# A change to a kernel

A Trainium2 kernel in raw Bass. Each change is traced through the code before it is run; then its result is given, and at the end why.

## The inputs

The reference program's inputs, by name, type and shape:

~~~text
x: float32 [12500, 256]
src: int32 [200000]
dst: int32 [200000]
L0_gnn_W_pre: float32 [256, 256]
L0_gnn_b_pre: float32 [256]
L0_gnn_W1: float32 [256, 256]
L0_gnn_b1: float32 [256]
L0_gnn_W2: float32 [256, 256]
L0_gnn_b2: float32 [256]
L0_gnn_W_post: float32 [256, 256]
L0_gnn_b_post: float32 [256]
L1_gnn_weight: float32 [256, 256]
L1_gnn_attn_l: float32 [4, 64]
L1_gnn_attn_r: float32 [4, 64]
~~~

## The kernel

This version passes the check below. Parts that the changes do not touch are left out, as marked.

~~~python
from contextlib import ExitStack
from math import ceil, sqrt
import numpy as np
import concourse.bass as bass
from concourse import mybir
ALU = mybir.AluOpType
ACT = mybir.ActivationFunctionType
AX = mybir.AxisListType
F32 = mybir.dt.float32
I32 = mybir.dt.int32
BF16 = mybir.dt.bfloat16
FP16 = mybir.dt.float16
# ... lines 13 to 16 left out
NT = 98
NP = NT * P
LAST = N - (NT - 1) * P
ET = 1563
PAD_DST = 16384
K = 19
TMAX = ET - K
RING = 47
TW = D + 1
XW = D + 4
GROUP = 7
# ... lines 28 to 37 left out
HW = 12
# ... lines 39 to 53 left out
RW = 3
# ... lines 55 to 59 left out
CUT0, QUAD0, PER, PART0 = 3, 8, 5, 87
STAGED = 61
assert 4 * NQ == ET + 1 and QUAD0 + NQ // PER + 1 <= PART0
# ... lines 63 to 99 left out
LB, UB = bounds()
# ... lines 101 to 103 left out
CONV = ((ET, K, LB, UB, 0), (ET2, K2, LB2, UB2, ET % RING))
# ... lines 105 to 118 left out
class Chain:
    def __init__(self, eng, sem):
        self.eng, self.sem, self.n = eng, sem, 0
    def did(self, ins):
        ins.then_inc(self.sem, 1)
# ... lines 124 to 126 left out
    def step(self, ins):
        self.did(ins)
# ... lines 129 to 131 left out
def views(c, nc):
# ... lines 133 to 145 left out
    big = sb("big", [P, RING * TW + 2 * K * P])
# ... lines 147 to 153 left out
    t.iota = sb("iota", [P, P])
# ... lines 155 to 166 left out
    t.win = sb("win", [P, 2, K])
# ... lines 168 to 176 left out
    t.S, _ = take(big, RING * TW, [2 * K, P])
# ... lines 178 to 213 left out
    assert o <= RING * TW + 2 * K * P, o
# ... lines 215 to 247 left out
    t.where, _ = take(work, o - 2 * (D + 8) - 3 * D, [2, NQ + 1], I32)
# ... lines 249 to 322 left out
    assert o <= RING * TW + K * P
    t.M, o = take(big, RING * TW + K * P, [4, BATCH * P])
    assert o <= RING * TW + 2 * K * P
# ... lines 326 to 336 left out
def semaphores(c, nc):
# ... lines 338 to 376 left out
    s.S = sem("S")
# ... lines 378 to 434 left out
    s.where = sem("where")
# ... lines 436 to 475 left out
def sp_begin(sp, t, s, a):
# ... lines 477 to 496 left out
    sp.dma_start(t.iota[:, :], bcast_rows(a.iota, P)).then_inc(s.bias, 16)
# ... lines 498 to 514 left out
def pool_begin(pool, ch, t, s):
    pool.iota(t.cbase, [[1, NPAIR]], base=-HOFF, channel_multiplier=0).then_inc(s.pool0, 1)
# ... lines 517 to 570 left out
def act_stats(act, ch, t, s, g):
# ... lines 572 to 576 left out
    for k in range(GROUP):
        ins = act.activation(t.junk[k], t.X[:, j0 + k, :], ACT.Identity, accum_out=total[:, k:k + 1])
    ch.step(ins)
    ch.step(act.activation(mean, total, ACT.Identity, scale=-1.0 / D))
    for k in range(GROUP):
        ins = act.activation(t.junk[k], t.X[:, j0 + k, :], ACT.Square, bias=mean[:, k:k + 1],
                             accum_out=square[:, k:k + 1])
    ch.did(ins)
# ... lines 585 to 623 left out
def dve_stats(v, t, s, g):
    v.wait_ge(s.x[g], 16)
    for j in range(g * GROUP, (g + 1) * GROUP):
        if j == NT - 1:
            v.wait_ge(s.x97, 16)
        ins = v.bn_stats(t.st[:, j, :], t.X[:, j, :])
    return ins
# ... lines 631 to 667 left out
    before = r * len(range(g % 6, NG, 6)) + g // 6
# ... lines 669 to 675 left out
def dve_table1(v, ch, t, s, r, g0, g1):
    for g in range(g0, g1):
        slot = table1_slot(v, s, g, r)
        for k in range(GROUP - (2 if g in NOT_POOL else 1), GROUP):
            ins = table1_rows(v, t, g * GROUP + k, slot + k, ch.step)
        ins.then_inc(s.tdve, 1)
# ... lines 682 to 689 left out
def act_table1(act, t, s, r):
# ... lines 691 to 696 left out
    for g in range(NG):
# ... lines 698 to 703 left out
        for k in range(GROUP - 2):
            j = j0 + k
            ins = act.activation(t.ring[:, slot + k, 0:D], t.X[:, j, :], ACT.Relu,
                                 bias=t.nb[:, j:j + 1], scale=t.sd[:, j:j + 1])
        ins.then_inc(s.tact, 1)
# ... lines 709 to 721 left out
def dve_begin(v, ch, t, s, ps):
# ... lines 723 to 738 left out
    for c in range(NOH):
# ... lines 740 to 745 left out
        for k in range(16):
            v.tensor_scalar(oh[:, k:k + 17:16, :], t.lob[:, :, a:b], float(k), None, ALU.is_equal)
        for k in range(HW):
            ins = v.tensor_scalar(oh[:, 32 + k:33 + k + HW:HW, :], t.hlb[:, :, a:b], float(k), None, ALU.is_equal)
        ins.then_inc(s.chunk, 1)
# ... lines 751 to 773 left out
    dve_stats(v, t, s, 11)
    dve_stats(v, t, s, 12)
    dve_table1(v, ch, t, s, 0, 8, 11)
    ch.step(dve_stats(v, t, s, 13))
    dve_variance(v, ch, t, *BATCHES[2])
    dve_scales(v, ch, t, s, 2, 0)
    dve_table1(v, ch, t, s, 0, 11, 12)
    v.wait_ge(s.wt, 16)
    v.tensor_copy(t.bpx[:, 0:P], t.bpre[:, 0:1].to_broadcast([P, P]))
    v.tensor_copy(t.bpx[:, P:2 * P], t.bpre[:, 1:2].to_broadcast([P, P])).then_inc(s.dve1, 1)
    wb = t.wb[:, :].rearrange("p (i t) -> p t i", t=2)
    ch.step(v.tensor_scalar(wb, t.dsti[0:1, :, 0:NT // 2], 4, None, ALU.logical_shift_right))
    v.tensor_scalar(t.row[0:1, 6, 0:NT], t.wb[:, :], 16.0, None, ALU.mult).then_inc(s.dve1, 1)
    v.tensor_copy(t.row[0:1, 7, 0:NT], t.wb[:, :])
    ch.did(v.memset(t.row[0:1, 1, 0:1], 0.0))
    dve_table1(v, ch, t, s, 0, 12, NG)
    dve_check(v, ch, t, s, ps)
def dve_check(v, ch, t, s, ps):
    v.wait_ge(s.pool0, DIFF)
    v.tensor_scalar(t.dstn, t.dstn, 0.0, None, ALU.max, ALU.add, accum_out=t.degs[:, NT:NT + 1])
    v.wait_ge(s.pool0, DSTF)
    v.wait_ge(s.pe0, WBR)
    ch.step(v.tensor_tensor(t.rel[:, :], t.dstf[:, 0:NT], ps.C[1][:, 0:NT], ALU.subtract))
    ch.step(v.tensor_scalar(t.over, t.rel[:, :], float(WIN), None, ALU.is_ge))
    v.tensor_reduce(t.degs[:, NT + 1:NT + 2], t.over, AX.X, ALU.add).then_inc(s.dve1, 1)
    cnt, R, b, q, one = (t.row[0:1, k, 0:NT] for k in range(5))
    R = t.row[0:1, 1, 0:NT + 1]
    ch.did(v.memset(one, 1.0))
    v.wait_ge(s.lbub, 16)
    v.wait_ge(s.pe0, COL)
    ch.did(v.tensor_copy(t.row[0:1, 5, 4:6], ps.Z[0:1, NT:NT + 2]))
    ch.step(v.tensor_copy(cnt, ps.Z[0:1, 0:NT]))
    ch.step(v.tensor_tensor_scan(R[:, 1:NT + 1], one, cnt, 0.0, ALU.mult, ALU.add))
    ch.step(v.tensor_copy(t.rowi[0:1, 0:NT], R[:, 0:NT]))
    ch.step(v.tensor_scalar(t.rowi[0:1, 0:NT], t.rowi[0:1, 0:NT], 7, None, ALU.logical_shift_right))
    ch.step(v.tensor_scalar(t.tj[:, :], t.rowi[0:1, 0:NT], TMAX, None, ALU.min))
    ch.step(v.tensor_copy(q, t.tj[:, :]))
    v.tensor_tensor(b, q, t.lbub[0:1, 0, :], ALU.is_ge)
    ch.step(v.tensor_tensor(cnt, q, t.lbub[0:1, 1, :], ALU.is_le))
    v.tensor_scalar(q, q, float(P), float(P * K), ALU.mult, ALU.add)
    ch.step(v.tensor_tensor(b, b, cnt, ALU.add))
    ch.step(v.tensor_tensor(q, R[:, 1:NT + 1], q, ALU.is_le))
    ch.step(v.tensor_scalar(cnt, t.row[0:1, 7, 0:NT], float(NWIN - 1), None, ALU.is_le))
    ch.step(v.tensor_tensor(b, b, q, ALU.add))
    ch.step(v.tensor_tensor(b, b, cnt, ALU.add))
    g = [t.row[0:1, 5, k:k + 1] for k in range(6)]
    ch.step(v.tensor_reduce(g[0], b, AX.X, ALU.add))
    ch.step(v.tensor_scalar(g[1], g[0], float(4 * NT), None, ALU.is_equal))
    ch.step(v.scalar_tensor_tensor(g[2], R[:, NT:NT + 1], float(E), g[1], ALU.is_equal, ALU.mult))
    ch.step(v.scalar_tensor_tensor(g[3], g[4], 0.0, g[2], ALU.is_equal, ALU.mult))
    ch.step(v.scalar_tensor_tensor(g[3], g[5], 0.0, g[3], ALU.is_equal, ALU.mult))
    v.tensor_copy(t.flag[:, :], g[3]).then_inc(s.flag, 1)
    ch.did(v.tensor_copy(t.ends[:, :], R))
def dve_heads(v, ch, t, s):
    v.wait_ge(s.heads, 48)
    for w in range(2):
        for k in range(2):
            ch.step(v.tensor_tensor(t.prodw, t.WG[:, k, 0:D], t.attn[:, w, :], ALU.mult))
            ch.step(v.tensor_reduce(t.WG[:, k, D + 4 * w:D + 4 * w + 4],
                                    t.prodw.rearrange("p (h d) -> p h d", h=4), AX.X, ALU.add))
def gather_wait(eng, s, u):
    eng.wait_ge(s.g[u % NSEM], 16 * (u // NSEM + 1))
def gather(pool, s, u, out, table, idx):
    if u >= NSEM:
        gather_wait(pool, s, u - NSEM)
    pool.indirect_dma_start(out, None, table, bass.IndirectOffsetOnAxis(idx, 0)).then_inc(s.g[u % NSEM], 16)
def pool_conv(pool, t, s, a, c):
    if c == 0:
        pool.wait_ge(s.src, 16)
        wait_table1(pool, s, 0)
    else:
        for b in range(2):
            pool.wait_ge(s.out[b], 16 * (RES0 // 2))
    table, w, idx = (a.T1, TW, t.srci) if c == 0 else (a.T2[0:RES0 * P, :], D, t.src2)
    done = 0
    for u in range(c * ET, (ET, ET + ET2)[c]):
        need = sum(1 for j in range(NT) if LB[j] <= u - RING) + sum(1 for j in range(NT) if LB2[j] <= u - ET - RING)
        if need > done:
            pool.wait_ge(s.agg, need)
            done = need
# ... lines 854 to 859 stand in the diff
        v.wait_ge(s.agg, i - 1)
    _, k, lb, ub, _ = CONV[i // NT]
    row, dst, code = ((t.tj, t.dstf, 0), (t.tj2, t.dst2, CODE))[i // NT]
# ... lines 863 to 871 stand in the diff
    v.wait_ge(s.self[b], 16 * (i // 2 + 1))
    if i >= 2:
        v.wait_ge(s.T, i - 1)
        v.wait_ge(s.U, i - 1)
    if fast:
        v.wait_ge(s.agg, i + 1)
        v.tensor_tensor(t.Y[:, b, 0:w], ps.A[b][:, 0:w], t.self[:, b, 0:w], ALU.add).then_inc(s.Y, 1)
    else:
        v.tensor_copy(t.Y[:, b, 0:w], t.self[:, b, 0:w]).then_inc(s.Y, 1)
def row_of_x(t, n, fast):
    return t.X[:, n if n < STAGED or not fast else NT - 2 + n % 2, :]
def dve_hidden(v, ch, t, s, ps, i, fast):
    j = i % NT
    b = i % 2
    dj = t.dinv[:, j:j + 1]
    v.wait_ge(s.Z, i + 1)
    if i < NT:
        v.wait_ge(s.Y, i + 1)
        if i >= 1:
            v.wait_ge(s.R, i)
        ch.step(v.scalar_tensor_tensor(t.U, t.bW[:, :], t.Y[:, b, D:TW], ps.Z[:, 0:D], ALU.mult, ALU.add))
        v.scalar_tensor_tensor(t.U, t.U, dj, t.b1[:, :], ALU.mult, ALU.add).then_inc(s.U, 1)
        if j < STAGED or not fast:
            ch.did(v.tensor_tensor(t.X[:, j, :], t.X[:, j, :], t.bp[:, :], ALU.add))
        return
    n = i - NT
    if n == 0:
        v.wait_ge(s.R, NT)
    else:
        v.wait_ge(s.T2, n)
    v.scalar_tensor_tensor(t.U, ps.Z[:, 0:D], dj, t.b2[:, :], ALU.mult, ALU.add).then_inc(s.U, 1)
def dve_norm(v, ch, t, s, ps, i, fast):
    if i < NT:
        return
    n = i - NT
    x = row_of_x(t, n, fast)
    if fast and n >= STAGED:
        v.wait_ge(s.xs[n % 2], 16 * len(range(STAGED + (n - STAGED) % 2, n + 1, 2)))
        ch.did(v.tensor_tensor(x, x, t.bp[:, :], ALU.add))
    v.wait_ge(s.Z2, n + 1)
    ch.sync()
    v.tensor_tensor(x, x, ps.Z2[:, 0:D], ALU.add).then_inc(s.X1, 1)
    v.wait_ge(s.X1, n + 1)
    ch.step(v.bn_stats(t.small[:, 0:6], x))
    ch.step(v.bn_aggr(t.small[:, 6:8], t.small[:, 0:6]))
    mean, ve, r, tmp, rs, nm = (t.small[:, k:k + 1] for k in (6, 8, 9, 10, 11, 12))
    v.tensor_scalar(ve, t.small[:, 7:8], EPS, None, ALU.add).then_inc(s.ve, 1)
    v.wait_ge(s.sdev, n + 1)
    ch.step(v.reciprocal(r, r))
    ch.step(v.scalar_tensor_tensor(tmp, r, ve, r, ALU.mult, ALU.mult))
    ch.step(v.tensor_scalar(tmp, tmp, -0.5, 1.5, ALU.mult, ALU.add))
    if n >= 1:
        v.wait_ge(s.H, n)
    ch.step(v.tensor_tensor(rs, r, tmp, ALU.mult))
    v.scalar_tensor_tensor(nm, mean, -1.0, rs, ALU.mult, ALU.mult).then_inc(s.rs, 1)
def act_sum(act, t, s, ps, i):
    act.wait_ge(s.T, i + 1)
    if i >= 2:
        act.wait_ge(s.Z, i - 1)
    act.copy(t.YT[:, i % 2, :], ps.T[:, 0:D]).then_inc(s.TC, 1)
def act_hidden(act, t, s, ps, i):
    b = i % 2
    if i < NT:
        act.wait_ge(s.U, i + 1)
        if i >= 2:
            act.wait_ge(s.out[b], 16 * (i // 2))
        act.activation(t.out[:, b, :], t.U, ACT.Relu, scale=t.dinv[:, i:i + 1]).then_inc(s.R, 1)
        return
    n = i - NT
    act.wait_ge(s.T2, n + 1)
    if n >= 1:
        act.wait_ge(s.Z2, n)
    act.activation(t.UT, ps.T[:, 0:D], ACT.Relu).then_inc(s.TC2, 1)
def act_norm(act, t, s, ps, i, fast):
    if i < NT:
        return
    n = i - NT
    act.wait_ge(s.ve, n + 1)
    act.activation(t.small[:, 9:10], t.small[:, 8:9], ACT.Sqrt).then_inc(s.sdev, 1)
    act.wait_ge(s.rs, n + 1)
# ... lines 952 to 1025 left out
        pe.wait_ge(s.H, n + 1)
        if n >= 1:
            pe.wait_ge(s.G3c if fast else s.TC3, n)
        pe_turn(pe, turned_norm(ps, fast), t.H, t.ident[:, :]).then_inc(s.T3, 1)
    def gat():
        pe.wait_ge(s.TC3, n + 1)
        c0 = XW if fast and n >= NX else 0
        out = heads_bank(ps, n, fast)
        pe.matmul(out, t.HT[:, 0:P], t.WG[:, 0, c0:], start=True, stop=False)
        pe.matmul(out, t.HT[:, P:D], t.WG[:, 1, c0:], start=False, stop=True).then_inc(s.Z3, 1)
    return {0: [turn_norm], 2: [gat]} if i >= NT else {}
def pe_first(pe, t, i):
    c, j = divmod(i, NT)
    return pe.value_load((t.tj, t.tj2)[c][0:1, j:j + 1], min_val=CONV[c][2][j], max_val=CONV[c][3][j])
def pe_sums(pe, t, s, ps, i, between, tj):
    c, j = divmod(i, NT)
    b = i % 2
    w = TW if c == 0 else D
    et, n, lb, ub, first = CONV[c]
    after = None
    pe.wait_ge(s.S, i + 1)
    if i >= 2:
        pe.wait_ge(s.Y, i - 1)
    seen = ub[j - 1] + n - 1 if j else -1
    for k in range(n):
        while seen < min(ub[j] + k, et - 1):
            seen += 1
            gather_wait(pe, s, c * ET + seen)
        rhs = t.ring[:, bass.ds((tj + (k + first)) % RING, 1), 0:w].rearrange("p a d -> p (a d)")
        mm = pe.matmul(ps.A[b][:, 0:w], t.S[:, b * K + k, :], rhs, start=(k == 0), stop=(k == n - 1))
        if k == 6 and j + 1 < NT:
            after = pe_first(pe, t, i + 1)
        if k < n - 1:
            for stage in between.get(k, ()):
                stage()
    mm.then_inc(s.agg, 1)
    for stage in between.get(n - 1, ()):
        stage()
    return after
def pe_between(pe, t, s, ps, i):
    stages = pe_dense_late(pe, t, s, ps, i - 1, True)
    for k, todo in pe_dense(pe, t, s, ps, i, True).items():
        stages.setdefault(k, []).extend(todo)
    if i < NT:
        pe_split(pe, t, s, ps, i, stages)
    if NT - 2 <= i < 2 * NT - 2:
        pe_counts(pe, t, s, ps, i + 2 - NT, stages)
    if NT - 1 <= i < 2 * NT - 1:
        pe_resident(pe, t, s, ps, i + 1 - NT, stages)
    todo = SLOTS.get(i + 1 - NT, []) if i >= NT else []
    place = PLACE6 if len(todo) > 3 else PLACE3
    for k, (n, ph, q) in enumerate(todo):
        stages.setdefault(place[k], []).append(lambda n=n, ph=ph, q=q: pe_look(pe, t, s, ps, n, ph, q))
    return stages
def pe_fast(pe, t, s, ps):
    pe.wait_ge(s.bias, 16 * 7)
    pe.wait_ge(s.act0, WCC)
    pe.wait_ge(s.act0, BWC)
    between = {}
    tj = pe_first(pe, t, 0)
    for i in range(NT):
        tj = pe_sums(pe, t, s, ps, i, between, tj)
        between = pe_between(pe, t, s, ps, i)
    stages = pe_dense(pe, t, s, ps, NT - 1, True)
    for k in sorted(stages):
        stages[k][0]()
        between[k].pop(0)
    with pe.If(regular2(pe, s, t)):
        tj = pe_first(pe, t, NT)
        for i in range(NT, 2 * NT):
            tj = pe_sums(pe, t, s, ps, i, between, tj)
            between = pe_between(pe, t, s, ps, i)
        pe_end(pe, t, s, ps, between)
    with pe.Else():
        pe_general_half(pe, t, s, ps, 1, 0)
def dve_fast(v, ch, t, s, ps):
    v.wait_ge(s.bias, 16 * 7)
    v.wait_ge(s.tact, NG)
    ch.sync()
    dve_onehot(v, ch, t, s, 0)
# ... lines 1106 to 1113 stand in the diff
        if i >= RES0:
            dve_hold(v, ch, t, s, i)
        if i >= NT - 2:
            dve_hots(v, ch, t, s, i + 2 - NT)
    n = ch.n
    with v.If(regular2(v, s, t)):
        dve_fast2(v, ch, t, s, ps)
    ch.n = n
    with v.Else():
        dve_redo(v, ch, t, s)
        dve_general_half(v, ch, t, s, ps, 1, 0)
        dve_attention(v, ch, t, s, ET)
def dve_fast2(v, ch, t, s, ps):
    for i in range(NT, 2 * NT - 1):
        todo = SLOTS.get(i + 1 - NT, [])
        if i + 1 - NT == min(SLOTS):
            dve_look_begin(v, ch, t, s)
        dve_sum(v, t, s, ps, i, True)
        early = 3 if len(todo) > 3 else 0 if todo and todo[0][1] in PAIRS else 1
        if todo and todo[0][2] == 0:
            dve_phase(v, ch, t, s, *todo[0][:2])
        for n, ph, q in todo[:4]:
            dve_own(v, t, s, n, q)
        if todo:
            dve_masks_of(v, ch, t, todo)
        if i + 2 < 2 * NT:
            dve_onehot(v, ch, t, s, i + 2)
        dve_hidden(v, ch, t, s, ps, i, True)
        if i + 2 < 2 * NT:
            dve_hots(v, ch, t, s, i + 2 - NT)
        if todo[:early]:
            dve_looks(v, ch, t, s, ps, todo, 0, early)
        for n, ph, q in todo[4:]:
            dve_own(v, t, s, n, q)
        dve_norm(v, ch, t, s, ps, i, True)
        if todo[early:]:
            dve_looks(v, ch, t, s, ps, todo, early, len(todo))
    dve_end(v, ch, t, s, ps)
def act_fast(act, t, s, ps):
    for i in range(NT):
        act_sum(act, t, s, ps, i)
        act_hidden(act, t, s, ps, i)
        act_split(act, t, s, ps, i)
    with act.If(regular2(act, s, t)):
        act_fast2(act, t, s, ps)
    with act.Else():
        act_general_half(act, t, s, ps, 1)
        act_attention(act, t, s)
def act_fast2(act, t, s, ps):
    act_counts(act, t, s, ps, 0)
    act_counts(act, t, s, ps, 1)
    for i in range(NT, 2 * NT - 1):
        act_turned(act, t, s, ps, i - 1, True)
        act_sum(act, t, s, ps, i)
        act_heads(act, t, s, ps, i - 1, True)
        act_hidden(act, t, s, ps, i)
        act_norm(act, t, s, ps, i, True)
        if i + 2 < 2 * NT:
            act_counts(act, t, s, ps, i + 2 - NT)
    act_end(act, t, s, ps)
def act_general_half(act, t, s, ps, c):
    for i in range(c * NT, (c + 1) * NT):
        act_sum(act, t, s, ps, i)
        act_hidden(act, t, s, ps, i)
        act_norm(act, t, s, ps, i, False)
        act_turned(act, t, s, ps, i, False)
        act_heads(act, t, s, ps, i, False)
def act_general(act, t, s, ps):
    for c in range(2):
        act_general_half(act, t, s, ps, c)
    act_attention(act, t, s)
def quads_of(i):
    n = PER * (i - QUAD0)
    return range(max(0, min(NQ, n)), max(0, min(NQ, n + PER)))
def parts_of(i):
    n = 2 * (i - PART0)
    return range(max(0, min(len(PARTS), n)), max(0, min(len(PARTS), n + 2)))
BELOW0 = PART0 + 1
PLAN_AT = PART0 + 7
assert PLAN_AT < NT - 2 and not parts_of(PLAN_AT) and not quads_of(PART0)
def sp_split_begin(sp, t, s, a):
    sp.dma_start(t.tri32, a.tri).then_inc(s.given, 16)
    sp.dma_start(t.iota32, bcast_rows(a.iota2, P)).then_inc(s.given, 16)
    sp.dma_start(t.basep, a.basep).then_inc(s.given, 16)
    sp.dma_start(t.qrow[0:1, 0, :], a.steps).then_inc(s.given, 16)
    sp.dma_start(t.lowi[0:NT, 0, :], a.src98).then_inc(s.given, 16)
    sp.dma_start(t.lowi[0:NT, 1, :], a.dst98).then_inc(s.given, 16)
    sp.wait_ge(s.zeros, 1)
    for r in range(4):
        sp.dma_start(a.KL[r, 0:ET2 * P].rearrange("(p n) -> p n", p=P), t.pos[:, 0:ET2]).then_inc(s.blank, 16)
        sp.dma_start(a.RL[r, LISTS - RT * P:LISTS].rearrange("(p n) -> p n", p=P),
                     t.pos[:, 0:RT]).then_inc(s.blank, 16)
    sp.wait_ge(s.lows, 1)
    sp.dma_start(a.LO.rearrange("r t e -> t r e"), t.lowb[0:NT]).then_inc(s.blank, 16)
def dve_split_begin(v, ch, t, s):
    v.memset(t.pos, 0.0).then_inc(s.zeros, 1)
    v.memset(t.ones, 1.0)
    v.memset(t.qrow[0:1, 2, :], 1.0)
    v.memset(t.qrow[0:1, 1, :], 0.0)
    v.memset(t.qrow[0:1, 3, :], 0.0)
    v.wait_ge(s.given, 96)
    v.tensor_copy(t.iota16, t.iota32)
    v.tensor_copy(t.small[:, 20:21], t.basep[:, 0:1])
    v.tensor_copy(t.tri, t.tri32)
    ch.step(v.tensor_scalar(t.lowi[0:NT], t.lowi[0:NT], P - 1, None, ALU.bitwise_and))
    v.tensor_copy(t.lowb[0:NT], t.lowi[0:NT]).then_inc(s.lows, 1)
def dve_cut(v, ch, t, s, ps, c):
    a, b = CUTS[c]
    n = b - a
    if c == 0:
        v.wait_ge(s.blank, 16 * 9)
    src, dst, si, di = t.srci[:, a:b], t.dstf[:, a:b], t.si[:, 0:n], t.di[:, 0:n]
    v.tensor_scalar(t.away[:, 0:n], src, float(RES0 * P), None, ALU.is_ge).then_inc(s.away, 1)
    v.tensor_copy(di, dst)
    ch.step(v.tensor_scalar(si, src, 7, None, ALU.logical_shift_right))
    v.tensor_copy(t.vals[:, a:b, 1], si)
    v.scalar_tensor_tensor(t.vals[:, a:b, 0], si, float(-P), src, ALU.mult, ALU.add)
    ch.step(v.tensor_scalar(di, di, 7, None, ALU.logical_shift_right))
    v.tensor_scalar(t.vals[:, a:b, 3], di, float(-CODE // P), None, ALU.add)
    v.scalar_tensor_tensor(t.vals[:, a:b, 2], di, float(-P), dst, ALU.mult, ALU.add)
    pos = t.pos[:, a:b].rearrange("p (g k) -> p g k", k=4)
    away = t.away[:, 0:n].rearrange("p (g k) -> p g k", k=4)
    v.wait_ge(s.away, c + 1)
    ch.step(v.scalar_tensor_tensor(pos, away, float(QUAD - 1), t.basep.unsqueeze(1).to_broadcast([P, n // 4, 4]),
                                   ALU.mult, ALU.max))
    v.wait_ge(s.rank, c + 1)
    v.tensor_tensor(pos, pos, ps.C[1][:, 0:n].rearrange("p (g k) -> p g k", k=4), ALU.subtract)
    ch.step(v.tensor_reduce(t.qrow[0:1, 1, a // 4:b // 4],
                            ps.C[0][0:1, 0:n].rearrange("p (g k) -> p g k", k=4), AX.X, ALU.add))
def pe_cut(pe, t, s, ps, c):
    a, b = CUTS[c]
    n = b - a
    pe.wait_ge(s.away, c + 1)
    rank = ps.C[1][:, 0:n].rearrange("p (g k) -> p g k", k=4)
    away = t.away[:, 0:n].rearrange("p (g k) -> p g k", k=4)
    pe.matmul(ps.C[1][:, 0:n], t.tri, t.away[:, 0:n], start=True, stop=False, skip_group_check=True)
    for m in range(1, 4):
        pe.matmul(rank[:, :, m:4], t.ones, away[:, :, 0:4 - m], start=False, stop=(m == 3), skip_group_check=True)
    pe.matmul(ps.C[0][0:1, 0:n], t.ones[:, 0:1], t.away[:, 0:n], start=True, stop=True).then_inc(s.rank, 1)
def dve_where(v, ch, t, s):
    steps, _, _, total, low = (t.qrow[0:1, k, :] for k in range(5))
    ch.step(v.tensor_tensor_scan(total[:, 1:], t.qrow[0:1, 2, 0:NQ], t.qrow[0:1, 1, 0:NQ], 0.0, ALU.mult, ALU.add))
    v.tensor_tensor(steps, steps, total, ALU.subtract)
# ... lines 1257 to 1264 stand in the diff
                        ALU.is_equal).then_inc(s.fold_v, 1)
    if n == 4 * NQ - 1:
        v.wait_ge(s.fold_v, 4 * NQ)
        v.memset(t.pos[0:4, 0:QUAD], 0.0).then_inc(s.zeros, 1)
def pe_quad_tile(pe, t, s, ps, n):
    q, k = divmod(n, 4)
    if k == 0 and q >= 2:
        pe.wait_ge(s.fold_a, q - 1)
    pe.wait_ge(s.fold_v, n + 1)
    pe.matmul(ps.LK[q % 2][0:4, :], t.vals[:, n, :], t.fold[:, n % 4, :], start=(k == 0),
              stop=(k == 3)).then_inc(s.fold_pe, 1)
def act_quads(act, t, s, ps, i):
    for q in quads_of(i):
        act.wait_ge(s.fold_pe, 4 * q + 4)
        if q >= 4:
            act.wait_ge(s.lists, 32 * (q - 3))
        act.copy(t.rows4[0:4, q % 4, :], ps.LK[q % 2][0:4, :]).then_inc(s.fold_a, 1)
def sp_quads(sp, t, s, a, i):
    qs = quads_of(i)
    end = qs[-1] + 1 if qs[-1] < NQ - 1 else NQ + 1
    n = end - qs[0]
    if qs[0] == 0:
        t.places = [[sp.alloc_register(f"place{k}_{q}") for q in range(PER + 1)] for k in range(2)]
        sp.wait_ge(s.where, 1)
    at = []
    for k in range(2):
        sp.reg_load(t.places[k][:n], t.where[0:1, k, qs[0]:end])
        at.append([sp.snap(r, min_val=0, max_val=LISTS - QUAD) for r in t.places[k][:n]])
    for q in qs:
        sp.wait_ge(s.fold_a, q + 1)
        if q == 0:
            sp.wait_ge(s.blank, 16 * 9)
        sp_lists(sp, t, s, a, q, at[0][q - qs[0]], at[1][q - qs[0]], t.rows4[0:4, q % 4, :])
    if end == NQ + 1:
        sp.wait_ge(s.zeros, 2)
        sp_lists(sp, t, s, a, NQ, at[0][n - 1], at[1][n - 1], t.pos[0:4, 0:QUAD])
        sp.wait_ge(s.lists, 32 * (NQ + 1))
def sp_lists(sp, t, s, a, q, up, down, row):
    if q:
        sp.wait_ge(s.lists, 32 * q)
    sp.dma_start(a.KL[:, bass.ds(up, QUAD)], row).then_inc(s.lists, 16)
    sp.dma_start(a.RL[:, bass.ds(down, QUAD)], row).then_inc(s.lists, 16)
def sp_parts(sp, t, s, a, i):
    for n in parts_of(i):
        c0, c1 = PARTS[n]
        if n >= 2:
            sp.wait_ge(s.back_pe, n - 1)
        src = a.RL[:, LISTS - RT * P:LISTS] if n == 0 else a.KL[:, c0 * P:c1 * P]
        sp.dma_start(t.back[0:c1 - c0, n % 2, :].rearrange("t (r e) -> t r e", e=P),
                     src.rearrange("r (t e) -> t r e", e=P)).then_inc(s.back[n % 2], 16)
def pe_part(pe, t, s, ps, n):
    c0, c1 = PARTS[n]
    w = c1 - c0
    pe.wait_ge(s.back[n % 2], 16 * (n // 2 + 1))
    if n < 2:
        pe.wait_ge(s.fold_a, NQ)
    else:
        pe.wait_ge(s.back_v, n - 1)
    for r in range(4):
        mm = pe.transpose(ps.LK[n % 2][:, r * P:r * P + w], t.back[0:w, n % 2, r * P:(r + 1) * P],
                          t.ident[0:w, 0:w])
    mm.then_inc(s.back_pe, 1)
def act_parts(act, t, s, ps, i):
    for n in parts_of(i):
        c0, c1 = PARTS[n]
        bank = ps.LK[n % 2][:, :].rearrange("p (r e) -> p r e", e=P)
        act.wait_ge(s.back_pe, n + 1)
        if n:
            act.wait_ge(s.back_v, n)
        act.activation(t.tmp4[:, :, 0:c1 - c0], bank[:, 1:4:2, 0:c1 - c0], ACT.Identity,
                       scale=float(P)).then_inc(s.back_a, 1)
def dve_parts4(v, ch, t, s, ps, i):
    for n in parts_of(i):
        c0, c1 = PARTS[n]
        w = c1 - c0
        bank = ps.LK[n % 2][:, :].rearrange("p (r e) -> p r e", e=P)
        v.wait_ge(s.back_a, n + 1)
        if n == 0:
            v.tensor_copy(t.rest[:, 0, :], bank[:, 0, :])
            v.tensor_scalar(t.rest[:, 2, :], bank[:, 3, :], float(CODE // P), None, ALU.add)
            v.tensor_scalar(t.rhib, bank[:, 3, :], float(CODE // P), None, ALU.add)
            ch.step(v.tensor_tensor(t.rest[:, 1, :], bank[:, 2, :], t.tmp4[:, 0, :], ALU.add))
            ins = v.tensor_scalar(t.rest[:, 1, :], t.rest[:, 1, :], float(-RES0 * P), None, ALU.add)
        else:
            v.tensor_tensor(t.src2[:, c0:c1], bank[:, 0, 0:w], t.tmp4[:, 0, 0:w], ALU.add)
            ins = v.tensor_tensor(t.dst2[:, c0:c1], bank[:, 2, 0:w], t.tmp4[:, 1, 0:w], ALU.add)
        ins.then_inc(s.back_v, 1)
def dve_below(v, ch, t, s, i):
    if i == BELOW0:
        v.wait_ge(s.back_v, 1)
        ch.step(v.tensor_scalar(t.low[:, 0, 0:NT], t.dinv[:, :], 1.0 / 16, None, ALU.is_lt))
        ch.step(v.tensor_reduce(t.below[:, NT:NT + 1], t.low[:, 0, 0:NT], AX.X, ALU.add))
    for j in range(1, NT + 1):
        if j * 4 // (NT + 1) != i - BELOW0:
            continue
        ins = v.tensor_scalar(t.low[:, j % RW, :], t.rhib, float(j), 0.0, ALU.is_lt, ALU.add,
                              accum_out=t.below[:, j - 1:j])
        if j % RW == RW - 1:
            ch.step(ins)
        elif j == NT:
            ins.then_inc(s.below, 1)
    if i == BELOW0 + 3 and NT % RW == RW - 1:
        v.sem_inc(s.below, 1)
def dve_plan(v, ch, t, s, ps):
    v.wait_ge(s.back_v, len(PARTS))
    rem, kept, at, lim, ok, tmp, g = (t.rws[0:1, k, 0:NT + 1] for k in range(7))
    lbub = t.rws[0:1, 7:9, 0:NT]
    r0 = t.rint[0:1, 0:NT]
    v.wait_ge(s.given, 112)
    v.wait_ge(s.belows, 1)
    v.memset(t.rws[0:1, 0, 0:1], 0.0)
    v.tensor_copy(t.rws[0:1, 6, 99:100], ps.C[0][0:1, NT:NT + 1])
    ch.step(v.tensor_copy(rem[:, 1:NT + 1], ps.C[0][0:1, 0:NT]))
    ch.step(v.tensor_tensor(kept, t.ends[:, :], rem, ALU.subtract))
    ch.step(v.tensor_copy(r0, kept[:, 0:NT]))
    ch.step(v.tensor_scalar(r0, r0, 7, None, ALU.logical_shift_right))
    ch.step(v.tensor_scalar(at[:, 0:NT], r0, float(TMAX2), None, ALU.min))
    ch.step(v.tensor_tensor(lim[:, 0:NT], at[:, 0:NT], lbub[:, 1, :], ALU.min))
    ch.step(v.tensor_tensor(lim[:, 0:NT], lim[:, 0:NT], lbub[:, 0, :], ALU.max))
    v.tensor_copy(t.tj2[:, :], lim[:, 0:NT])
    v.tensor_tensor(ok[:, 0:NT], lim[:, 0:NT], at[:, 0:NT], ALU.is_equal)
    ch.step(v.tensor_scalar(tmp[:, 0:NT], lim[:, 0:NT], float(P), float(P * K2), ALU.mult, ALU.add))
    ch.step(v.tensor_tensor(tmp[:, 0:NT], kept[:, 1:NT + 1], tmp[:, 0:NT], ALU.is_le))
    ch.step(v.tensor_tensor(ok[:, 0:NT], ok[:, 0:NT], tmp[:, 0:NT], ALU.add))
    ch.step(v.tensor_copy(r0, rem[:, 0:NT]))
    ch.step(v.tensor_scalar(r0, r0, 7, None, ALU.logical_shift_right))
    ch.step(v.tensor_scalar(at[:, 0:NT], r0, float(RT - RW), None, ALU.min))
    v.tensor_scalar(lim[:, 0:NT], at[:, 0:NT], -1.0, float(RT - RW), ALU.mult, ALU.add)
    ch.step(v.tensor_scalar(tmp[:, 0:NT], at[:, 0:NT], float(P), float(P * RW), ALU.mult, ALU.add))
    v.tensor_copy(t.rj[:, :], lim[:, 0:NT])
    ch.step(v.tensor_tensor(tmp[:, 0:NT], rem[:, 1:NT + 1], tmp[:, 0:NT], ALU.is_le))
    ch.step(v.tensor_tensor(ok[:, 0:NT], ok[:, 0:NT], tmp[:, 0:NT], ALU.add))
    ch.step(v.tensor_reduce(g[:, 0:1], ok[:, 0:NT], AX.X, ALU.add))
    ch.step(v.tensor_scalar(g[:, 1:2], g[:, 0:1], float(3 * NT), None, ALU.is_equal))
    ch.step(v.scalar_tensor_tensor(g[:, 2:3], t.rws[0:1, 6, 99:100], 0.0, g[:, 1:2], ALU.is_equal, ALU.mult))
    v.tensor_copy(t.flag2[:, :], g[:, 2:3]).then_inc(s.flag2, 1)
def dve_split(v, ch, t, s, ps, i):
    if i == 0:
        dve_split_begin(v, ch, t, s)
    if 0 <= i - CUT0 < len(CUTS):
# ... lines 1405 to 1412 stand in the diff
    if i == PLAN_AT:
        dve_plan(v, ch, t, s, ps)
def pe_split(pe, t, s, ps, i, stages):
    def put(k, f):
        stages.setdefault(k, []).append(f)
    if 0 <= i - CUT0 < len(CUTS):
        put(8, lambda: pe_cut(pe, t, s, ps, i - CUT0))
    tiles = [4 * q + k for q in quads_of(i) for k in range(4)]
    for m, n in enumerate(tiles):
        put(5 + m * 11 // len(tiles), lambda n=n: pe_quad_tile(pe, t, s, ps, n))
    for m, n in enumerate(parts_of(i)):
        put(8 + 6 * m, lambda n=n: pe_part(pe, t, s, ps, n))
    if i == PLAN_AT:
        put(2, lambda: pe_below(pe, t, s, ps))
def pe_below(pe, t, s, ps):
    pe.wait_ge(s.below, 1)
    pe.matmul(ps.C[0][0:1, 0:NT + 1], t.onesc[:, :], t.below, start=True, stop=True).then_inc(s.belows, 1)
def act_split(act, t, s, ps, i):
    act_quads(act, t, s, ps, i)
    act_parts(act, t, s, ps, i)
def sp_split(sp, t, s, a, i):
    if i == 0:
        sp_split_begin(sp, t, s, a)
    if quads_of(i):
        sp_quads(sp, t, s, a, i)
    sp_parts(sp, t, s, a, i)
    if i == PLAN_AT:
        sp.wait_ge(s.back_v, len(PARTS))
        sp.dma_start(t.rws[0:1, 7:9, 0:NT], a.lbub2).then_inc(s.given, 16)
def dve_hold(v, ch, t, s, i):
    k = i - RES0
    v.wait_ge(s.R, i + 1)
    x = t.out[:, i % 2, :]
    for part in range(3):
        res = t.res[:, part, k * D:(k + 1) * D]
        ch.step(v.tensor_copy(res, x))
        if part < 2:
            ch.step(v.tensor_tensor(t.U, x, res, ALU.subtract))
            x = t.U
    v.sem_inc(s.res, 1)
FILLS = [(k, min(k + 512, RES * P)) for k in range(0, RES * P, 512)]
NF = len(FILLS)
def dve_hots(v, ch, t, s, n):
    if n:
        v.wait_ge(s.cnt_pe, NF * n)
    r = v.value_load(t.rj[0:1, n:n + 1], min_val=0, max_val=RT - RW)
    v.tensor_copy(t.rwin[:, 0:2, :], t.rest[:, 0:2, bass.ds(r, RW)])
    ch.step(v.tensor_scalar(t.rwin[:, 2, :], t.rest[:, 2, bass.ds(r, RW)], float(n), None, ALU.is_equal))
    for k in range(RW):
        v.tensor_scalar(t.low[:, k, :], t.iota16[:, 0:P], t.rwin[:, 0, k:k + 1], t.rwin[:, 2, k:k + 1],
                        ALU.is_equal, ALU.mult)
        ins = v.tensor_scalar(t.hots[:, k, :], t.iota16, t.rwin[:, 1, k:k + 1], None, ALU.is_equal)
    ins.then_inc(s.hots, 1)
def pe_counts(pe, t, s, ps, n, stages):
    def fill(n, f):
        c0, c1 = FILLS[f]
        pe.wait_ge(s.hots, n + 1)
        if NF * n + f:
            pe.wait_ge(s.cnt_a, NF * n + f)
        for k in range(RW):
            mm = pe.matmul(ps.C[0][:, 0:c1 - c0], t.low[:, k, :], t.hots[:, k, c0:c1], start=(k == 0),
                           stop=(k == RW - 1))
        mm.then_inc(s.cnt_pe, 1)
    if n == 0:
        todo = [(12, 0, 0)]
    elif n == 1:
        todo = [(1 + f, 0, f) for f in range(1, NF)] + [(2 + NF + 2 * f, 1, f) for f in range(NF)]
    else:
        todo = [(11 + 4 * f, n, f) for f in range(NF)]
    for k, m, f in todo:
        stages.setdefault(k, []).append(lambda m=m, f=f: fill(m, f))
def act_counts(act, t, s, ps, n):
    for f, (c0, c1) in enumerate(FILLS):
        act.wait_ge(s.cnt_pe, NF * n + f + 1)
        if f == 0 and n >= 2:
            act.wait_ge(s.dense, n - 1)
        act.copy(t.cnts[n % 2][:, c0:c1], ps.C[0][:, 0:c1 - c0]).then_inc(s.cnt_a, 1)
DENSE_AT = (2, 3, 5, 7, 8, 10, 11, 12)
def pe_resident(pe, t, s, ps, n, stages):
    def product(k):
# ... lines 1493 to 1535 left out
def dve_own(v, t, s, n, q):
# ... lines 1537 to 1539 left out
    v.tensor_scalar(own, own, t.small[:, 20:21], None, ALU.is_equal).then_inc(s.oe, 1)
# ... lines 1541 to 1585 left out
def dve_masks_of(v, ch, t, todo):
# ... lines 1587 to 1589 left out
    ch.did(v.tensor_tensor(t.mask[:, 0:(c1 - c0) * G].rearrange("p (e g) -> p e g", g=G),
                           t.iota[:, base:base + G].unsqueeze(1).to_broadcast([P, c1 - c0, G]),
                           hi[:, c0:c1].unsqueeze(2).to_broadcast([P, c1 - c0, G]), ALU.is_equal))
# ... lines 1593 to 1696 left out
def dve_own_all(v, t, s, h, a, b):
    v.wait_ge(s.own[h], 16)
    own = t.OLall[:, a:b, :].rearrange("p e l -> p (e l)")
    v.tensor_scalar(own, own, t.small[:, 20:21], None, ALU.is_equal).then_inc(s.oe, 1)
# ... lines 1701 to 1755 left out
def dve_mask_d(v, ch, t):
    ch.did(v.tensor_tensor(t.maskd.rearrange("p (e g) -> p e g", g=PD),
                           t.iota[:, PD0:NT].unsqueeze(1).to_broadcast([P, NT, PD]),
                           t.srchi[:, :].unsqueeze(2).to_broadcast([P, NT, PD]), ALU.is_equal))
def dve_same(v, ch, t, lo, hi):
    ch.did(v.tensor_tensor(t.same32[:, lo:hi, :], t.iota[:, 0:WIN].unsqueeze(1).to_broadcast([P, hi - lo, WIN]),
                           t.rel[:, lo:hi].unsqueeze(2).to_broadcast([P, hi - lo, WIN]), ALU.is_equal))
# ... lines 1763 to 1785 left out
def dve_end(v, ch, t, s, ps):
# ... lines 1787 to 1800 left out
    for what in tail_dve():
# ... lines 1802 to 1804 left out
        elif what[0] == "S":
# ... lines 1806 to 1913 left out
def dve_attention(v, ch, t, s, u0):
# ... lines 1915 to 1919 left out
    for g in range(NG):
# ... lines 1921 to 1934 left out
        for h in range(4):
            xh = xt[:, :, h * 64:(h + 1) * 64]
            ins = v.tensor_tensor(xh, xh, t.z2[:, :, h:h + 1].to_broadcast([P, GROUP, 64]), ALU.mult)
        ch.step(ins)
# ... lines 1939 to 1941 left out
        for h in range(4):
            x = t.X[:, j0:j0 + GROUP, h * 64:(h + 1) * 64]
            ins = v.tensor_tensor(x, x, t.tmp, ALU.add)
        ins.then_inc(s.fin, 1)
# ... lines 1946 to 1960 left out
def dve_count(v, ch, t, s, ps):
# ... lines 1962 to 1968 left out
    with v.Fori(0, ET) as e:
# ... lines 1970 to 1974 left out
        v.tensor_scalar(t.OL, t.iota[:, :], t.col2[:, 0:1], None, ALU.is_equal)
        v.tensor_scalar(t.OHI, t.iota[:, :], t.col2[:, 1:2], None, ALU.is_equal).then_inc(s.fhot, 1)
# ... lines 1977 to 1994 left out
def dve_edges(v, ch, t, s, ps, c, b):
    w = TW if c == 0 else D
    v.wait_ge(s.fready, 2)
    with v.Fori(0, ET) as e:
# ... lines 1999 to 2005 left out
        v.tensor_scalar(t.same, ps.A[0][:, 0:P], t.dcol, None, ALU.is_equal).then_inc(s.fdiag, 1)
# ... lines 2007 to 2116 left out
def program(nc, a):
    with ExitStack() as c:
# ... lines 2119 to 2121 left out
        bank = [c.enter_context(nc.psum_tensor(f"bank{k}", [P, 512], F32)) for k in range(8)]
# ... lines 2123 to 2187 left out
def layout(inputs):
# ... lines 2189 to 2200 left out
    return {
# ... lines 2202 to 2219 left out
        "iota": np.arange(P, dtype=np.float32),
# ... lines 2221 to 2229 left out
def kernel(**inputs):
# ... lines 2231 to 2259 left out
    a.iota = given("iota")
# ... lines 2261 to 2282 left out
~~~

## The check

Each version is built for the chip and then run in the instruction-level simulator with its race detector on. The run must end, and the outputs must be finite and agree with the reference within bounds. A version can fail by a data race, a semaphore race, a deadlock, NaN or inf, wrong values, a read of memory that it has not written, or a refusal by the build. The simulator fills memory that was never written with NaN and refuses most reads of bytes that still belong to an earlier tile. The race detector takes semaphore waits and drains, with what follows from them, as order. Queue order serves between TensorE's matmuls and transposes, except in the row-tile case below; on another engine it does not order a compute instruction's write after an earlier compute instruction's read, whatever the distance. It also counts as data races, when nothing orders them, two engines on one PSUM bank and 32-partition quadrant, reads included; two matmuls from different row tiles of one tiling mode into one bank and quadrant; and two Pool instructions in which different Q7 cores both read or both write the same 16 partitions, the cores being counted from each operand's start partition. A wait on an engine's compute instruction covers its earlier compute instructions. Most reads of SBUF or PSUM bytes last written under another tensor's name are refused, padding included.

## Change 1, to the kernel above

~~~diff
--- before.py
+++ after.py
@@ -854,6 +854,9 @@
         e = u - c * ET
         gather(pool, s, u, t.ring[:, u % RING, 0:w], table, idx[:, e:e + 1])
 def dve_onehot(v, ch, t, s, i):
+    dve_window(v, ch, t, s, i)
+    dve_hot(v, t, s, i, 0, CONV[i // NT][1])
+def dve_window(v, ch, t, s, i):
     j = i % NT
     b = i % 2
     if i >= 2:
@@ -863,9 +866,13 @@
     tj = v.value_load(row[0:1, j:j + 1], min_val=lb[j], max_val=ub[j])
     w = t.win[:, b, 0:k]
     ch.step(v.tensor_scalar(w, dst[:, bass.ds(tj, k)], float(code - P * j), None, ALU.add))
-    for q in range(k):
-        ins = v.tensor_scalar(t.S[:, b * K + q, :], t.iota[:, :], w[:, q:q + 1], None, ALU.is_equal)
-    ins.then_inc(s.S, 1)
+def dve_hot(v, t, s, i, q0, q1):
+    b = i % 2
+    k = CONV[i // NT][1]
+    for q in range(q0, q1):
+        ins = v.tensor_scalar(t.S[:, b * K + q, :], t.iota[:, :], t.win[:, b, q:q + 1], None, ALU.is_equal)
+    if q1 == k:
+        ins.then_inc(s.S, 1)
 def dve_sum(v, t, s, ps, i, fast):
     b = i % 2
     w = TW if i < NT else D
@@ -1106,8 +1113,18 @@
     dve_onehot(v, ch, t, s, 1)
     for i in range(NT):
         dve_sum(v, t, s, ps, i, True)
-        dve_onehot(v, ch, t, s, i + 2)
+        k = CONV[(i + 2) // NT][1]
+        dve_quads(v, t, s, i, 0, 1)
+        dve_window(v, ch, t, s, i + 2)
+        dve_hot(v, t, s, i + 2, 0, 5)
+        dve_quads(v, t, s, i, 1, 2)
+        dve_hot(v, t, s, i + 2, 5, 10)
         dve_hidden(v, ch, t, s, ps, i, True)
+        dve_quads(v, t, s, i, 2, 3)
+        dve_hot(v, t, s, i + 2, 10, 15)
+        dve_quads(v, t, s, i, 3, 4)
+        dve_hot(v, t, s, i + 2, 15, k)
+        dve_quads(v, t, s, i, 4, PER)
         if i == 2:
             dve_heads(v, ch, t, s)
         dve_split(v, ch, t, s, ps, i)
@@ -1257,8 +1274,13 @@
     ch.step(v.tensor_scalar(low, total, -1.0, float(LISTS - QUAD), ALU.mult, ALU.add))
     v.tensor_copy(t.where[0:1, 0, :], steps)
     v.tensor_copy(t.where[0:1, 1, :], low).then_inc(s.where, 1)
-def dve_quads(v, t, s, i):
-    for n in range(4 * quads_of(i)[0], 4 * quads_of(i)[-1] + 4):
+def dve_quads(v, t, s, i, q0, q1):
+    quads = quads_of(i)[q0:q1]
+    if not quads:
+        return
+    if quads[0] == 0:
+        v.wait_ge(s.where, 1)
+    for n in range(4 * quads[0], 4 * quads[-1] + 4):
         if n >= 4:
             v.wait_ge(s.fold_pe, n - 3)
         v.tensor_scalar(t.fold[:, n % 4, :], t.iota16[:, 0:QUAD], t.pos[:, n:n + 1], None,
@@ -1405,8 +1427,6 @@
         dve_cut(v, ch, t, s, ps, i - CUT0)
     if i - CUT0 == len(CUTS):
         dve_where(v, ch, t, s)
-    if quads_of(i):
-        dve_quads(v, t, s, i)
     dve_parts4(v, ch, t, s, ps, i)
     if 0 <= i - BELOW0 < 4:
         dve_below(v, ch, t, s, i)
~~~

### Trace

1. The hunks in order.
 - `dve_onehot` becomes `dve_window` (agg wait, tj load, `t.win[:, b]`) plus `dve_hot` over 0 to k.
 - `dve_hot` writes `t.S[:, b*K+q]` for a sub-range and increments `s.S` only when `q1 == k`.
 - The `dve_fast` loop interleaves five `dve_quads` slices with the window, four hot ranges (0-5, 5-10, 10-15, 15-k) and `dve_hidden`.
 - `dve_quads` takes a slice of `quads_of(i)`, returns when it is empty, and waits `s.where` at quad 0. It touches `t.fold`, `t.pos`, `s.fold_v` and `s.fold_pe`.
 - `dve_split` loses its `dve_quads` call.

2. Split of onehot. The write to `t.win[:, b, 0:k]` is inside `ch.step`, so later hot reads follow a wait. Can the window of index i+2 overwrite `t.win` while the hot reads of index i are open? For index m, `v.wait_ge(s.agg, m - 1)` means that `pe_sums(m-2)` completed. That call began with `pe.wait_ge(s.S, m - 1)`, and that `s.S` increment sits on the last hot instruction of m-2. All earlier DVE reads are covered, and so are the PE reads of `t.S` in slot b. Closed.

3. `s.S` counts and ranges. For K = 19 the ranges are 0-5, 5-10, 10-15 and 15-19; only the last has q1 == 19, so there is one increment per index. For i = 96 and 97 the index is at least NT = 98 and k = K2. If K2 were 15 or less, `dve_hot(..., 15, k)` would have an empty range and an unbound `ins`.
 - K2 is in the omitted lines. Two printed facts bear on it: c = 1 stages are put at `11 + 4 * f`, and `PE` runs stages only for k up to n - 1.
 - With more than one fill, stage 15 must exist, so K2 is at least 16. The mean load also suggests it: 1563/98 is about 15.9 tiles per destination at K = 19, and removing the few resident source tiles lowers it slightly. No printed line contradicts K2 > 15.

4. Slices of `quads_of`. NQ = 391 since 4*NQ = 1564. At i = 7, n = -5 gives an empty range. At i = 8 it is 0..4, at i = 40 it is 160..164, and at i = 86 it is 390 alone. At 86 slice 0:1 holds 390 and the others are empty and return. Every quad is issued once, in ascending order. Tile 1563 still triggers `v.wait_ge(s.fold_v, 4 * NQ)` before the memset of `t.pos`, so all reads of `t.pos` by fold instructions are done. `t.zeros` reaches 2 as before.

5. The new `v.wait_ge(s.where, 1)`. It comes at i = 8, slice 0. `dve_where` runs at i = CUT0 + len(CUTS) = 3 + len(CUTS), in `dve_split`, which is now after the quads. Is it before i = 8? With four cuts it is i = 7 and the wait is met. With five cuts it would be i = 8 and DVE would block on itself.
 - CUTS is left out. A cut writes `ps.C[1][:, 0:n]`, one 512-column bank, and 1564 columns need at least four such cuts (3*512 = 1536). Four gives where at 7, one trip ahead of QUAD0 = 8. The printed lines do not fix the count, so this is a residual risk.

6. Data before the first fold. `t.pos` columns are finished by the `tensor_tensor` with `ALU.subtract` in `dve_cut`; the next `ch.step` reduce covers them, and the `s.where` increment covers all earlier DVE instructions. PE reads of `t.away` and other cut temporaries ended before `s.rank`, which each cut waits on. `t.iota16` was written at i = 0. Whatever DVE left in bytes reused by `t.fold` is therefore ordered. Closed.

7. Fold slots. Tile n writes `t.fold[:, n % 4]` after `s.fold_pe >= n-3`, meaning tile n-4 was consumed. PE consumed it after `s.fold_v >= n-3`, so write after write and write after read are both ordered. Position in the loop does not alter this.

8. Deadlock, quad slices before `dve_hidden`. Take i = 40: q0 = 160, n0 = 640. PE runs the tiles of i = 40 inside `pe_sums(41)` at stages 5 + m*11//20. `pe_sums(41)` needs `s.S >= 42`, given in trip 39 (index 41), and `s.Y >= 40`, given by `dve_sum(39)`. So it starts without anything from trip 40's hot ranges.
 - Slice 0 (640..643) waits `fold_pe` 637..640. Tiles up to 639 ran in `pe_sums(40)` at stages up to 15, before `s.agg` 41, which `dve_sum(40)` waited on. No new stall.
 - Slice 1 (644..647) waits up to 644: tiles 640..643, at stages 5, 5, 6, 6 of `pe_sums(41)`. Tile 640 needs `fold_a >= 159`, which ACT gives in trip 39 after `act_hidden(39)`; its `s.U >= 40` came from `dve_hidden(39)`.

9. Does PE need `dve_hidden(40)` before stage 6? The Z matmul must be issued before tile 640: in the old order DVE wrote fold tile 640 only after `dve_hidden(40)`, which waits `s.Z >= 41`, while PE at stage 5 waits `fold_v >= 641`. A Z matmul after that tile would have hung the passing version. Its inputs come from `s.Y >= 41` (given in `dve_sum(40)`) and `act_sum(40)`, which precedes `act_hidden(40)`. Bank reuse of Z can only ask for an earlier U. Thus slice 1 can finish before hidden.

10. Quads after hidden. Slice 2 (648..651) waits up to 648, so tiles 644..647; tile 644 needs `fold_a >= 160`, the last quad of ACT trip 39. Slice 3 needs tile 648, which waits `fold_a >= 161`: ACT trip 40 copies quad 160 after `act_hidden(40)`, whose U is already given. Slice 4 needs `fold_a >= 162`, quad 161.
 - ACT's list waits for quads 160 and 161 are 32*157 and 32*158, meaning lists 156 and 157, written by `sp_quads(39)`. SP waits there on `fold_a`, already available. The remainder of SP's loop is left out, but the printed waits on this path close.

11. The delayed `s.S`. The last hot range gives `s.S` = 43 after slice 3, and only `pe_sums(42)` needs it. PE stages in `pe_sums(41)` never wait for it, so no cycle forms. At i = 97 there are no quads; the Z of index 97 comes from the explicit `stages[k][0]()` loop ahead of `regular2`, independent of the hot of index 99. `dve_window(98)` at i = 96 still follows `dve_plan` at 94.

12. Remaining neighbours. `dve_hidden` keeps its own waits on `s.R` and `s.Y`. Its unstepped write of `t.X` is covered by later chain waits as a `ch.did`. `dve_parts4` starts at 87, after the last quad at 86. The fold and hot instructions keep their earlier operands, so no new operand form appears. `ch` calls per trip are equal in number, so the count saved in `n = ch.n` stays consistent.

13. Weighing. The riskiest new access is fold tile 0 ahead of `dve_split`, closed by `v.wait_ge(s.where, 1)` provided that where runs at trip 7. The riskiest new wait is slice 1 before hidden, closed by the Z matmul standing ahead of stage-5 tiles and by ACT trip i-1. Unseen K2 and CUTS leave some doubt (a refusal or a hang), but nothing printed points to either. Forecast: the change should pass.

Verdict before the run: it passes the check (chance of passing: 83 in 100).

### Result

The version passed the check. It also gave the right result on a Trainium2 chip.

## Why change 1 passed

A near version failed with a data race:

~~~text
RaceCondition: Single-core race (core 0)
WRITE(sb_X) without proper synchronization with prior op READ(sb_X) which is DVE instruction #659, but this WRITE is only synchronized with DVE instructions through #658.
Prior Instruction I-80106 : DVE TensorCopy wait:S[s_wait_v]>=124 out=[dt.int32@sb_work_set+2310:[[3716, 1], [1, 392]]] in=[dt.float32@sb_X_set+15616:[[25088, 1], [1, 392]]] 
[cut]
~~~

From that version to this one:

~~~diff
--- before.py
+++ after.py
@@ -1279,4 +1279,6 @@
     if not quads:
         return
+    if quads[0] == 0:
+        v.wait_ge(s.where, 1)
     for n in range(4 * quads[0], 4 * quads[-1] + 4):
         if n >= 4:
~~~

The weakest place is fold tile 0, now issued at the head of trip 8. `dve_where` ends trip 7 with two plain copies into `t.where`; only the second increments `s.where`. The near version's message names the first: a copy of 392 = NQ + 1 elements from `sb_X_set` into int32, which fits `v.tensor_copy(t.where[0:1, 0, :], steps)`. So the `steps` row lies in X's bytes. The late write to `sb_X` is likely a fold write; the printed part of the message does not name it, and the placement of `t.fold` is left out.

The write was ordered only through #658, likely the preceding `ch.step`. Between the copies and slice 0 stands only `dve_sum(8)`, whose waits cover nothing as late as #659.

The check's rule decides: on DVE, queue order does not put a compute instruction's write after an earlier compute instruction's read, but a wait on a compute instruction covers the earlier compute instructions. `v.wait_ge(s.where, 1)` waits on the second copy and therefore covers #659.

In the kernel before the change, the quads followed `dve_onehot` and `dve_hidden`; their `ch.step` waits on later DVE instructions gave that cover. The move removed it and the added wait restores it.

The trace in hindsight. The forecast was right. Step 6 decided it: the `s.where` increment covers all earlier DVE instructions, so bytes reused by `t.fold` are ordered. It did not identify the read of the `steps` row that the near version exposed.

One false name: step 4's "`t.zeros` reaches 2"; the semaphore is `s.zeros`. The tile, stage and semaphore numbers of steps 8 to 11 recount correctly.

Steps 3 and 5 left K2 and the length of CUTS open because those lines are left out. The pass settles both: K2 is at least 16, since `dve_hot(..., 15, k)` found an instruction, and there are at most four cuts, since the wait at trip 8 was met. With the 512-column bank that makes four.

To carry over. When DVE work moves earlier in a loop, list which chain waits used to stand between it and the last DVE reads of the bytes it reuses, and check that a wait on a later instruction still covers those reads.
